# Ordering of the GpSimd constant setup and of the window-row copies into the second key stack

A Trainium2 kernel in raw Bass, reviewed for correctness before it was run.

## The reference

~~~python
import numpy as np
import jax
import jax.numpy as jnp
def _softmax(x, axis=-1):
    return jax.nn.softmax(x, axis=axis)
def _gelu(x):
    return jax.nn.gelu(x, approximate=True)
def _silu(x):
    return jax.nn.silu(x)
def _sigmoid(x):
    return jax.nn.sigmoid(x)
def _layernorm(x, axis=-1, eps=1e-05):
    m = jnp.mean(x, axis=axis, keepdims=True)
    v = jnp.var(x, axis=axis, keepdims=True)
    return (x - m) / jnp.sqrt(v + eps)
def _scatter_add(tgt, idx, src, axis=0):
    return tgt.at[idx].add(src)
def _segment_sum(src, seg, n):
    return jax.ops.segment_sum(src, seg, n)
kernel_name = 'mk_seq_postln_d1_jaxref_r4_eec7fc'
def setup_inputs(seed: int=0):
    np.random.seed(seed)
    _w = jnp.asarray
    def _L0_attn_setup():
        import jax, jax.numpy as jnp
        import numpy as np
        B, T, C = (2, 512, 256)
        N_HEAD = 16
        HEAD_DIM = C // N_HEAD
        ATTN_MODE = 'local'
        LOCAL_ATTN_CTX = 64
        def build_mask(n, attn_mode, local_attn_ctx):
            i = jnp.arange(n)[:, None]
            j = jnp.arange(n)[None, :]
            causal = j <= i
            if attn_mode == 'all':
                return causal
            if attn_mode == 'local':
                return causal & (j >= i - local_attn_ctx)
            if attn_mode == 'strided':
                return causal & (j % local_attn_ctx == 0)
            raise ValueError(attn_mode)
        key = jax.random.key(seed)
        k1, k2, k3 = jax.random.split(key, 3)
        s = 0.02
        return {'x': jax.random.normal(k1, (B, T, C), dtype=jnp.float32), 'W_attn': jax.random.normal(k2, (C, 3 * C), dtype=jnp.float32) * s, 'b_attn': jnp.zeros((3 * C,), dtype=jnp.float32), 'W_proj': jax.random.normal(k3, (C, C), dtype=jnp.float32) * s, 'b_proj': jnp.zeros((C,), dtype=jnp.float32)}
    _L0_attn_in = _L0_attn_setup()
    def _L0_ffn_setup():
        import jax, jax.numpy as jnp
        import numpy as np
        LN_EPS = 1e-12
        key = jax.random.key(seed)
        ks = jax.random.split(key, 8)
        B, S, H, I, E = (4, 512, 256, 1024, 8)
        sH = 1.0 / np.sqrt(H)
        sI = 1.0 / np.sqrt(I)
        return {'hidden_states': jax.random.normal(ks[0], (B, S, H), dtype=jnp.float32), 'Wr': jax.random.uniform(ks[1], (E, H), jnp.float32, -sH, sH), 'W1': jax.random.uniform(ks[2], (E, H, I), jnp.float32, -sH, sH), 'b1': jax.random.uniform(ks[3], (E, I), jnp.float32, -sH, sH), 'Wo': jax.random.uniform(ks[4], (I, H), jnp.float32, -sI, sI), 'bo': jax.random.uniform(ks[5], (H,), jnp.float32, -sI, sI), 'gamma': jnp.ones((H,), jnp.float32), 'beta': jnp.zeros((H,), jnp.float32)}
    _L0_ffn_in = _L0_ffn_setup()
    _d = {'L0_attn_x': _L0_attn_in['x'], 'L0_attn_W_attn': _L0_attn_in['W_attn'], 'L0_attn_b_attn': _L0_attn_in['b_attn'], 'L0_attn_W_proj': _L0_attn_in['W_proj'], 'L0_attn_b_proj': _L0_attn_in['b_proj'], 'L0_ffn_Wr': _L0_ffn_in['Wr'], 'L0_ffn_W1': _L0_ffn_in['W1'], 'L0_ffn_b1': _L0_ffn_in['b1'], 'L0_ffn_Wo': _L0_ffn_in['Wo'], 'L0_ffn_bo': _L0_ffn_in['bo'], 'L0_ffn_gamma': _L0_ffn_in['gamma'], 'L0_ffn_beta': _L0_ffn_in['beta']}
    _x0 = _d['L0_attn_x']
    _d['L0_attn_x'] = jax.random.normal(jax.random.fold_in(jax.random.key(seed), 1), (2, 2048, 256), dtype=_x0.dtype)
    del _x0
    return _d
def reference(L0_attn_x, L0_attn_W_attn, L0_attn_b_attn, L0_attn_W_proj, L0_attn_b_proj, L0_ffn_Wr, L0_ffn_W1, L0_ffn_b1, L0_ffn_Wo, L0_ffn_bo, L0_ffn_gamma, L0_ffn_beta):
    def _L0_attn_ref(x, W_attn, b_attn, W_proj, b_proj):
        import jax, jax.numpy as jnp
        import numpy as np
        B, T, C = (2, 512, 256)
        N_HEAD = 16
        HEAD_DIM = C // N_HEAD
        ATTN_MODE = 'local'
        LOCAL_ATTN_CTX = 64
        def build_mask(n, attn_mode, local_attn_ctx):
            i = jnp.arange(n)[:, None]
            j = jnp.arange(n)[None, :]
            causal = j <= i
            if attn_mode == 'all':
                return causal
            if attn_mode == 'local':
                return causal & (j >= i - local_attn_ctx)
            if attn_mode == 'strided':
                return causal & (j % local_attn_ctx == 0)
            raise ValueError(attn_mode)
        b, t, c = x.shape
        qkv = x @ W_attn + b_attn
        q, k, v = jnp.split(qkv, 3, axis=-1)
        def heads(a):
            return a.reshape(b, t, N_HEAD, HEAD_DIM).transpose(0, 2, 1, 3)
        q, k, v = (heads(q), heads(k), heads(v))
        scale = 1.0 / np.sqrt(HEAD_DIM)
        scores = jnp.einsum('bhtd,bhsd->bhts', q, k) * scale
        mask = build_mask(t, ATTN_MODE, LOCAL_ATTN_CTX)
        scores = jnp.where(mask[None, None], scores, -jnp.inf)
        attn = jax.nn.softmax(scores, axis=-1)
        out = jnp.einsum('bhts,bhsd->bhtd', attn, v)
        out = out.transpose(0, 2, 1, 3).reshape(b, t, c)
        return out @ W_proj + b_proj
    def _L0_ffn_ref(hidden_states, Wr, W1, b1, Wo, bo, gamma, beta):
        import jax, jax.numpy as jnp
        import numpy as np
        LN_EPS = 1e-12
        B, S, H = hidden_states.shape
        E = Wr.shape[0]
        x = hidden_states.reshape(-1, H)
        router_logits = x @ Wr.T
        expert_idx = jnp.argmax(jax.nn.softmax(router_logits, axis=-1), axis=-1)
        inter = jnp.zeros((x.shape[0], W1.shape[2]), dtype=x.dtype)
        for e in range(E):
            mask = (expert_idx == e)[:, None].astype(x.dtype)
            inter = inter + mask * jax.nn.gelu(x @ W1[e] + b1[e], approximate=False)
        y = inter @ Wo + bo + x
        mu = jnp.mean(y, axis=-1, keepdims=True)
        var = jnp.mean(jnp.square(y - mu), axis=-1, keepdims=True)
        out = (y - mu) * jax.lax.rsqrt(var + LN_EPS) * gamma + beta
        return out.reshape(B, S, H)
    x = L0_attn_x
    x = _layernorm(x + _L0_attn_ref(x, L0_attn_W_attn, L0_attn_b_attn, L0_attn_W_proj, L0_attn_b_proj), axis=-1)
    x = _layernorm(x + _L0_ffn_ref(x, L0_ffn_Wr, L0_ffn_W1, L0_ffn_b1, L0_ffn_Wo, L0_ffn_bo, L0_ffn_gamma, L0_ffn_beta), axis=-1)
    return x
_drawn_inputs = setup_inputs
def setup_inputs(seed=0):
    import zlib
    import numpy as np
    out = dict(_drawn_inputs(seed))
    spreads = {'L0_attn_b_attn': (0.0, 0.1),
     'L0_attn_b_proj': (0.0, 0.1),
     'L0_ffn_gamma': (1.0, 0.2),
     'L0_ffn_beta': (0.0, 0.1)}
    factors = {'L0_attn_W_attn': 3.177, 'L0_ffn_b1': 8.0, 'L0_ffn_bo': 5.907}
    for name, (base, spread) in spreads.items():
        noise = np.random.default_rng([zlib.crc32(name.encode()), seed]).standard_normal(out[name].shape)
        drawn = base * np.exp(spread * noise) if base else spread * noise
        out[name] = jnp.asarray(drawn.astype(out[name].dtype))
    for name, factor in factors.items():
        out[name] = (out[name] * factor).astype(out[name].dtype)
    return out
~~~

## The kernel before

This version failed with a data race:

~~~text
RaceCondition: Serialization hazard (Pool instruction with Q7 core 6 writing SBUF partitions 96-111 then Pool instruction with Q7 core 0 writing SBUF partitions 96-111): the earlier instruction is Pool instruction #62 and engine Pool is only synchronized with Pool instructions through #51 when the current instruction issues; two Q7 cores both reading, or both writing, the same 16 SBUF partitions at the same time can corrupt data and hang the Pool engine (seen on trn2 hardware). Make the Pool engine wait for the earlier instruction's completion before it issues the current one.
Earlier instruction:
I-2738 :  PL Memset out=[dt.float32@eps_ffn_set:[[1, 128], [1, 1]]] mode=Const constant=730643660 
Current instruction:
I-2746 :  PL TensorCopy out=[dt.float16@ks1_set+786432:[[8192, 32], [1024, 4], [256, 2], [1, 128]]] in=[dt.float16@probs_set+393728:[[4096, 32], [1, 1024]]] 
~~~

Parts that the change does not touch are left out, as marked.

~~~python
import concourse.bass as bass
from concourse import mybir
from contextlib import ExitStack
def attention_then_routed_ffn(
    nc: bass.Bass,
    x: bass.AP,
    w_attn: bass.AP,
    b_attn: bass.AP,
    w_proj: bass.AP,
    b_proj: bass.AP,
    w_router: bass.AP,
    w1: bass.AP,
    b1: bass.AP,
    w_out: bass.AP,
    b_out: bass.AP,
    gamma: bass.AP,
    beta: bass.AP,
    out: bass.AP,
):
    f32, f16, bf16 = mybir.dt.float32, mybir.dt.float16, mybir.dt.bfloat16
    i32 = mybir.dt.int32
    ALU = mybir.AluOpType
    ACT = mybir.ActivationFunctionType
    AX = mybir.AxisListType
    P = 128
    B, T, C = x.shape
    E, _, I = w1.shape
    N = B * T
    HEADS = 16
    HD = C // HEADS
    BLK = 64
    SCALE = float(HD) ** -0.5
    TILES = N // P
    SEQ = T // P
    CC = C // P
    PAIRS = HEADS // 2
    STRIPS = PAIRS // CC
    UNITS_T = CC * 2
    STACK = 3 * HD
    MROWS = STACK + BLK
    ALIGNED = 2 * STACK
    LEAD = 4
    VRING = 4
    VW = 3 * HD
    IC = I // P
    HALF = P // 2
    MIXED = E // 2
    SLOT_TILES = TILES + MIXED
    ENTRIES = TILES + 2 * MIXED
    SOURCES = 3 * E
    WHOLE = (N - E * (P - 1)) // P
    REGION = N + P
    SLOTS = E * REGION + E * P
    W_UP = 64.0
    W_DOWN = 1.0 / W_UP
    DEN = 1.0 / 256
    EPS_OUTER, EPS_FFN = 1e-5, 1e-12
    ONE, MASKED = 32768.0, -65504.0
    SHUT = -1e30
    ROW = C + 1
    NO_TOKEN = 1 << 20
    UNITS = E * CC
# ... lines 63 to 66 left out
    slots = nc.dram_tensor("slots", [SLOTS, ROW], f32, kind="Internal").ap()
    qk_s = nc.dram_tensor("qk_s", [2, TILES // 2, P, 3, CC, 2 * P], f16, kind="Internal").ap()
    PARTS = ((0, 0, 1), (0, 1, 0))
# ... lines 70 to 73 left out
    with ctx:
        def sb(name, shape, dt):
            return ctx.enter_context(nc.sbuf_tensor(name, shape, dt))
        def sem(name):
            return ctx.enter_context(nc.semaphore(name))
# ... lines 79 to 112 left out
        XRING = 9
# ... lines 114 to 126 left out
        ident_w = stage[0:BLK, 2 * P:4 * P]
        last_rows = stage[ALIGNED:P, 4 * P:4 * P + 2 * PAIRS * P].rearrange("p (b i c n) -> p b i c n", b=2, i=STRIPS, c=CC)
        rden = sb("rden", [P, BLK], f32)
        rden_hi = sb("rden_hi", [P, BLK], f16)
# ... lines 131 to 211 left out
        ps = ctx.enter_context(nc.psum_tensor("ps", [P, 8, 512], f32))
# ... lines 213 to 243 left out
        disp_st = [sem(f"disp_st{k}") for k in range(2)]
        consts_done, consts_step, masks_done, zeros_done, less_step = sem("consts_done"), sem("consts_step"), sem("masks_done"), sem("zeros_done"), sem("less_step")
        ident_done, bqk_clear = sem("ident_done"), sem("bqk_clear")
        last_done = sem("last_done")
        window_done = [sem(f"window_done{k}") for k in range(2)]
        whi_done, wlo_done, bqkl_done = sem("whi_done"), sem("wlo_done"), sem("bqkl_done")
        centre_step, turned_out, bias_done, lb_done = sem("centre_step"), sem("turned_out"), sem("bias_done"), sem("lb_done")
# ... lines 251 to 279 left out
        QK_LOADS, ATTN_LOADS, SMALL_LOADS, FFN_LOADS = 2, 3, 2, 4
        QK_STORES, ROW_STORES = 6, 3
        N_CONSTS = 1
# ... lines 283 to 288 left out
        FIRST, LAST = -LEAD, TILES + 2
# ... lines 290 to 297 left out
        WO_AT, WO_PIECES = 8, 4
        def wo_piece(it):
            n = it - WO_AT
            return slice(n * IC // WO_PIECES, (n + 1) * IC // WO_PIECES) if 0 <= n < WO_PIECES else None
        def window_rows(k, b, e, t):
            return ks[k][ALIGNED:P, b, :, :].rearrange("r (i e m) (t n) -> r i e m t n", e=2, m=CC, t=2)[:, :, e, :, t, :]
        def first_block(t, b):
# ... lines 305 to 332 left out
                sp.dma_start(ks[k][1:ALIGNED:2, :, :, :].rearrange("p b h n -> p (b h) n"),
                             mask_w[STACK:ALIGNED, :].unsqueeze(1).broadcast_to([ALIGNED - STACK, 2 * HEADS, 2 * P]))\
                    .then_inc(rows_st[k], 16)
            sp.wait_ge(zeros_done, 1)
            sp.wait_ge(masks_done, 1)
            constant_rows(0)
            def stack_sources(g):
                return (qk_s[w, g].rearrange("(h d) j m n -> (d j) h m n", d=HD) for w in range(2))
            def windows(g, m, new):
                k = g % 2
                dst = ks[k][0:ALIGNED:2, 0, :, :].rearrange("r (h m) n -> r h m n", m=CC)[:, :, m, :]
                sp.dma_start(dst[:, :, BLK:2 * P], new[:, :, m, 0:2 * P - BLK]).then_inc(stack_ld[k], 16)
                if g > 0:
                    prev = qk_s[1, g - 1].rearrange("(h d) j m n -> (d j) h m n", d=HD)
                    sp.dma_start(dst[:, :, 0:BLK], prev[:, :, m, 2 * P - BLK:2 * P]).then_inc(stack_ld[k], 16)
            def stacks_begin(g):
                k = g % 2
                sp.wait_ge(qk_st[k], 16 * QK_STORES * (g // 2 + 1))
                wait(sp, st_done, 4 * (2 * g - 2))
                q, new = stack_sources(g)
                sp.dma_start(qs[k][0:ALIGNED:2, :, :].rearrange("r (h m) n -> r h (m n)", m=CC),
                             q.rearrange("r h m n -> r h (m n)")).then_inc(stack_ld[k], 16)
                windows(g, 0, new)
            def stacks_end(g):
                k = g % 2
                q, new = stack_sources(g)
                windows(g, 1, new)
                sp.dma_start(ks[k][0:ALIGNED:2, 1, :, :].rearrange("r (h m) n -> r h (m n)", m=CC),
                             new.rearrange("r h m n -> r h (m n)")).then_inc(stack_ld[k], 16)
            for it in range(FIRST, LAST + 1):
                m = it
                if a_tile(m):
                    sp.wait_ge(v_out, m + 1)
                    wait(sp, pv_done, 4 * (m - VRING) + 4)
                    sp.dma_start(v_even[m % VRING][BLK:P, :, :], v_odd[m % VRING][0:BLK, :, :])\
                        .then_inc(vtop_ld[m % 2], 16)
                    if a_tile(m + 1):
                        wait(sp, pv_done, 4 * (m + 1 - VRING) + 4)
                        sp.dma_start(v_even[(m + 1) % VRING][0:BLK, :, :], v_odd[m % VRING][BLK:P, :, :])\
                            .then_inc(vlow_ld[(m + 1) % 2], 16)
                if it % 2 == 0 and a_tile(it + 2):
                    stacks_begin((it + 2) // 2)
                    if it < 0:
                        stacks_end((it + 2) // 2)
                if it % 2 == 1 and it > 0 and a_tile(it + 1):
                    stacks_end((it + 1) // 2)
                n = it
                if a_tile(n):
                    cols = slice(n % 2 * I // 2, (n % 2 + 1) * I // 2)
                    wait(sp, w1l_done, n - 1)
                    sp.dma_start(w1_in[:, cols], w1_units[n // 2][:, cols]).then_inc(w1_ld[n % 2], 16)
                n = it + LEAD + 2
                if a_tile(n) and n > 2:
                    wait(sp, xT_done, n - 2)
                    wait(sp, y_done, n + 1 - XRING)
                    if 6 <= n < XRING:
                        sp.wait_ge(wlo_done, 2)
                    sp.dma_start(xin[n % XRING], x_rows[n]).then_inc(xin_ld[n % 3], 16)
                if it == FIRST + 2:
                    constant_rows(1)
                if it == 2:
                    sp.dma_start(slots[E * REGION:SLOTS, :].rearrange("(j p) c -> p j c", p=P),
                                 fill[:, :].unsqueeze(1).broadcast_to([P, E, ROW])).then_inc(fill_st, 16)
                if it == 4:
                    sp.dma_start(wo_in, w_out.rearrange("(k p) n -> p k n", p=P)).then_inc(ffn_w_ld, 16)
                    for dst, src in ((bo, b_out), (gam[:, :], gamma), (bet, beta)):
                        sp.dma_start(dst, src.unsqueeze(0).broadcast_to([P, C])).then_inc(ffn_w_ld, 16)
                n = it + LEAD
                if n % 2 == 1 and a_tile(n):
                    g = n // 2
                    for part in range(2):
                        sp.wait_ge(qkl_done if part else qkh_done, n + 1)
                        for w in range(2):
                            for term in range(3):
                                if PARTS[w][term] == part:
                                    sp.dma_start(qk_s[w, g, :, term, :, :].rearrange("p m n -> p (m n)"),
                                                 qk[g % 2][part][:, w, :, :].rearrange("p m n -> p (m n)"))\
                                        .then_inc(qk_st[g % 2], 16)
            sp.wait_ge(bases_known, 1)
            for k in range(2):
                sp.wait_ge(disp_st[k], 16 * TILES // 2)
            def rows_of(dst, t, first, last, landing):
                n = P // len(entries(t))
                for k, entry in enumerate(entries(t)):
                    at = sp.value_load(base[0:1, entry:entry + 1], min_val=0, max_val=SLOTS - n)
                    sp.dma_start(dst[k * n:(k + 1) * n, :], slots[bass.ds(at, n), first:last]).then_inc(landing, 16)
            rows_of(xa[0], 0, 0, C, xa_ld[0])
            rows_of(xa[1], 1, 0, C, xa_ld[1])
            rows_of(xr[0], 0, 0, C, xr_ld[0])
            sp.wait_ge(sT_done, 1)
            rows_of(xa[0], 2, 0, C, xa_ld[0])
            for j in range(SLOT_TILES):
                p, t = j % 2, j + 3
                if t == WHOLE:
                    sp.wait_ge(fill_st, 16)
                    sp.wait_ge(pad_st, 16 * E)
                if t == TILES:
                    sp.wait_ge(bases_known, 2)
                if t < SLOT_TILES:
                    sp.wait_ge(sT_done, t - 1)
                    rows_of(xa[1 - p], t, 0, C, xa_ld[1 - p])
                if j + 1 < SLOT_TILES:
                    wait(sp, x_past_done, j)
                    rows_of(xr[1 - p], j + 1, 0, C, xr_ld[1 - p])
                wait(sp, number_out, j - 1)
                rows_of(token[p], j, C - 1, ROW, token_ld[p])
                e = j - 4
                if 0 <= e < E:
                    at = sp.value_load(pad_at[0:1, e:e + 1], min_val=0, max_val=SLOTS - P)
                    sp.dma_start(slots[bass.ds(at, P), :], fill[:, :]).then_inc(pad_st, 16)
            sp.wait_ge(out_st[0], 16 * ((SLOT_TILES + 1) // 2))
            sp.wait_ge(out_st[1], 16 * (SLOT_TILES // 2))
        @block.gpsimd
        def _(pool):
            step = [0]
            def link(ins):
                step[0] += 1
                ins.then_inc(consts_step, 1)
                pool.wait_ge(consts_step, step[0])
            nc.gpsimd.memset(ones16[:, :], 1.0)
            link(nc.gpsimd.memset(ident[:, :], 0.0))
            nc.gpsimd.affine_select(out=ident[:, :], in_=ident[:, :], compare_op=ALU.not_equal, fill=1.0,
                                    base=0, pattern=[[-1, P]], channel_multiplier=1).then_inc(ident_done, 1)
            nc.gpsimd.memset(bqk[:, :], 0.0).then_inc(bqk_clear, 1)
            pool.wait_ge(bqk_clear, 1)
            link(nc.gpsimd.memset(mask_w, 0.0))
            for sign, base in ((1, STACK), (-1, BLK - STACK)):
                link(nc.gpsimd.affine_select(
                    out=mask_w.rearrange("p (t k) -> p t k", k=P), in_=mask_w.rearrange("p (t k) -> p t k", k=P),
                    compare_op=ALU.is_ge, fill=MASKED, base=base, pattern=[[0, 2], [sign, P]], channel_multiplier=-sign))
            link(nc.gpsimd.memset(ident_w, 0.0))
            link(nc.gpsimd.affine_select(
                out=ident_w.rearrange("p (t k) -> p t k", k=BLK), in_=ident_w.rearrange("p (t k) -> p t k", k=BLK),
                compare_op=ALU.not_equal, fill=ONE, base=0, pattern=[[0, 4], [-1, BLK]], channel_multiplier=1))
            nc.gpsimd.memset(zero[:, :], 0.0).then_inc(masks_done, 1)
            pool.wait_ge(masks_done, 1)
            link(nc.gpsimd.affine_select(out=mask_w[ALIGNED:P, 0:P], in_=mask_w[ALIGNED:P, 0:P], compare_op=ALU.is_ge,
                                         fill=0.0, base=MROWS - ALIGNED - 1, pattern=[[0, P]], channel_multiplier=-1))
            for b in range(2):
                link(nc.gpsimd.tensor_copy(
                    last_rows[:, b, :, :, :],
                    mask_w[ALIGNED:P, 0:P].unsqueeze(1).unsqueeze(1).broadcast_to([P - ALIGNED, STRIPS, CC, P])))
                link(nc.gpsimd.affine_select(
                    out=last_rows[:, b, :, :, :], in_=last_rows[:, b, :, :, :], compare_op=ALU.not_equal, fill=-ONE,
                    base=ALIGNED - MROWS - STRIPS * b, pattern=[[-1, STRIPS], [-2 * STRIPS, CC], [0, P]],
                    channel_multiplier=1))
            nc.gpsimd.memset(zero[:, :], 0.0).then_inc(last_done, 1)
            pool.wait_ge(last_done, 1)
            link(nc.gpsimd.tensor_copy(ident_b[:, :], ident[:, :]))
            link(nc.gpsimd.memset(shut[:, :], 0.0))
            link(nc.gpsimd.memset(shut[:, 0:BLK], SHUT))
            for k in range(2):
                link(nc.gpsimd.memset(mx[k][:, :], 0.0))
                for e in range(2):
                    r = slice(BLK * e, BLK * e + BLK)
                    link(nc.gpsimd.affine_select(
                        out=mx[k][r, 0:MROWS - ALIGNED], in_=mx[k][r, 0:MROWS - ALIGNED], compare_op=ALU.not_equal,
                        fill=ONE * ONE, base=STACK - ALIGNED, pattern=[[-1, MROWS - ALIGNED]], channel_multiplier=1))
            link(nc.gpsimd.memset(fill[:, :], 0.0))
            link(nc.gpsimd.memset(fill[:, C:ROW], float(NO_TOKEN)))
            link(nc.gpsimd.memset(sel[:, :, :], DEN))
            link(nc.gpsimd.affine_select(out=sel[:, :, :], in_=sel[:, :, :], compare_op=ALU.is_ge, fill=0.0,
                                         base=0, pattern=[[-4, 2 * UNITS_T], [1, 32]], channel_multiplier=0))
            link(nc.gpsimd.affine_select(out=sel[:, :, :], in_=sel[:, :, :], compare_op=ALU.is_ge, fill=0.0,
                                         base=3, pattern=[[4, 2 * UNITS_T], [-1, 32]], channel_multiplier=0))
            link(nc.gpsimd.memset(spread[:, :, :], 0.0))
            for u in range(UNITS_T):
                for part in range(2):
                    link(nc.gpsimd.affine_select(
                        out=spread[:, u, :].rearrange("p (i e d) -> p i e d", e=2, d=HD),
                        in_=spread[:, u, :].rearrange("p (i e d) -> p i e d", e=2, d=HD),
                        compare_op=ALU.not_equal, fill=W_DOWN * DEN, base=-8 * u - part,
                        pattern=[[-32, STRIPS], [-4, 2], [0, HD]], channel_multiplier=1))
            for k in range(VRING):
                nc.gpsimd.memset(v_odd[k][:, :, :], 0.0)
            nc.gpsimd.memset(v_even[0][:, :, :], 0.0)
            link(nc.gpsimd.memset(ones_b[:, :], 1.0))
            link(nc.gpsimd.affine_select(out=before[:, :], in_=ones_b[:, :], compare_op=ALU.is_ge, fill=0.0,
                                         base=-1, pattern=[[1, P]], channel_multiplier=-1))
            for k in range(2):
                nc.gpsimd.iota(row[k][:, C:ROW], pattern=[[0, 1]], base=k * P, channel_multiplier=1,
                               allow_small_or_imprecise_dtypes=True)
            for start in (place[1][:, 1, :], region_at[:, :], begin[:, 0:E]):
                nc.gpsimd.iota(start, pattern=[[REGION, E]], base=0, channel_multiplier=0,
                               allow_small_or_imprecise_dtypes=True)
            nc.gpsimd.iota(desc[:, :], pattern=[[-1, E]], base=E, channel_multiplier=0,
                           allow_small_or_imprecise_dtypes=True)
            nc.gpsimd.memset(ones_e[:, :], 1.0)
            for const, value in ((two_tiles, 2.0 * P), (power, -0.5), (eps_outer, EPS_OUTER), (eps_ffn, EPS_FFN)):
                nc.gpsimd.memset(const[:, :], value)
            nc.gpsimd.memset(begin[:, SOURCES:SOURCES + 1], float(E * REGION))
            nc.gpsimd.memset(upto_s[:, 0:1], 0.0)
            def count_up(out, pattern, base=0):
                return nc.gpsimd.iota(out, pattern=pattern, base=base, channel_multiplier=0,
                                      allow_small_or_imprecise_dtypes=True)
            count_up(thresholds[:, :, :], [[0, E], [HALF, 2 * TILES + 1]])
            count_up(run_no[:, :], [[1, TILES]])
            count_up(half_no[:, :], [[1, 2 * MIXED]], TILES)
            count_up(half_up[:, :].rearrange("p (t h) -> p t h", h=2), [[1, MIXED], [1, 2]])
            count_up(second[:, :].rearrange("p (t h) -> p t h", h=2), [[0, MIXED], [HALF, 2]]).then_inc(consts_done, 1)
            for b in range(2):
                for e, t in ((0, 0), (0, 1), (1, 0), (1, 1)):
                    last = nc.gpsimd.tensor_copy(window_rows(1, b, e, t), last_rows[:, b, :, :, :])
                last.then_inc(window_done[1], 1)
            pool.wait_ge(attn_w_ld, 16 * ATTN_LOADS)
            for it in range(FIRST, LAST + 1):
                n = it - 3
                if a_tile(n):
                    apart(pool)
                    wait(pool, number_done, n - 1)
                    pool.wait_ge(slot_done, n + 1)
                    pool.wait_ge(x1_done, n + 1)
                    nc.gpsimd.indirect_dma_start(
                        out=slots, out_offset=bass.IndirectOffsetOnAxis(ap=slot_of[n % 2][:, :], axis=0),
                        in_=row[n % 2][:, :], in_offset=None, bounds_check=SLOTS - 1, oob_is_err=False)\
                        .then_inc(disp_st[n % 2], 16)
                n = it - 2
                if a_tile(n):
                    pool.wait_ge(mv_done, n + 1)
                    wait(pool, x1_done, n)
                    nc.gpsimd.tensor_tensor(less_mean[:, :], zero[:, :], meanvar[:, 0:1], ALU.subtract)
                    nc.gpsimd.tensor_tensor(veps[:, :], meanvar[:, 1:2], eps_outer[:, :], ALU.add)\
                        .then_inc(veps_done, 1)
                    pool.wait_ge(veps_done, n + 1)
                    nc.gpsimd.tensor_tensor(rstd[:, :], veps[:, :], power[:, :], ALU.pow).then_inc(rstd_done, 1)
                    pool.wait_ge(rstd_done, n + 1)
                    nc.gpsimd.tensor_tensor(shift_by[:, :], less_mean[:, :], rstd[:, :], ALU.mult)\
                        .then_inc(shift_done, 1)
                n = it - 1
                if a_tile(n):
                    if n == 0:
                        pool.wait_ge(bias_done, 1)
                    pool.wait_ge(xT_done, n + 1)
                    nc.gpsimd.tensor_tensor(xin[n % XRING], xin[n % XRING], bp[:, :], ALU.add).then_inc(xrb_done, 1)
                n = it - 2
                if a_tile(n) and n >= 2:
                    wait(pool, disp_st[n % 2], 16 * (n // 2))
                    wait(pool, number_done, n - 2)
                    nc.gpsimd.tensor_tensor(row[n % 2][:, C:ROW], row[n % 2][:, C:ROW], two_tiles[:, :], ALU.add)\
                        .then_inc(number_done, 1)
                n = it - 1
                if a_tile(n):
                    pool.wait_ge(att_done, n + 1)
                    wait(pool, proj_done, n)
                    nc.gpsimd.tensor_copy(attT[0][:, :, :], att[:, :, :]).then_inc(ah_done, 1)
                    pool.wait_ge(ah_done, n + 1)
                    nc.gpsimd.tensor_tensor(attT[1][:, :, :], att[:, :, :], attT[0][:, :, :], ALU.subtract)\
                        .then_inc(al_done, 1)
            pool.wait_ge(ffn_w_ld, 16 * FFN_LOADS)
            def body3(j, p, load, up, down, norm, emit):
                if down:
                    pool.wait_ge(xr_ld[p], 16 * landed(j))
                    wait(pool, y2_done, j - 1)
                    wait(pool, z_done, j - 1)
                    nc.gpsimd.tensor_tensor(x_past[p], xr[p].unsqueeze(1).broadcast_to([P, 2, C]), past_bias[:, :, :], ALU.add)\
                        .then_inc(x_past_done, 1)
                if norm:
                    pool.wait_ge(mva_done, j)
                    wait(pool, z_done, j - 1)
                    nc.gpsimd.tensor_tensor(ve_a[:, :], mv_a[:, 1:2], eps_ffn[:, :], ALU.add)\
                        .then_inc(vea_done, 1)
                    pool.wait_ge(vea_done, j)
                    nc.gpsimd.tensor_tensor(rs_a[:, :], ve_a[:, :], power[:, :], ALU.pow)\
                        .then_inc(rsa_done, 1)
                if emit:
                    apart(pool)
                    pool.wait_ge(fin_done, j - 1)
                    pool.wait_ge(number_out, j - 1)
                    nc.gpsimd.indirect_dma_start(
                        out=out_rows, out_offset=bass.IndirectOffsetOnAxis(ap=token_i[p][:, :], axis=0),
                        in_=fin[p], in_offset=None, bounds_check=N - 1, oob_is_err=False)\
                        .then_inc(out_st[p], 16)
                if norm:
                    pool.wait_ge(mvb_done, j)
                    wait(pool, fin_done, j - 1)
                    nc.gpsimd.tensor_tensor(ve_b[:, :], mv_b[:, 1:2], eps_outer[:, :], ALU.add)\
                        .then_inc(veb_done, 1)
                    pool.wait_ge(veb_done, j)
                    nc.gpsimd.tensor_tensor(rs_b[:, :], ve_b[:, :], power[:, :], ALU.pow)\
                        .then_inc(rsb_done, 1)
            walk_slots(body3)
        @block.scalar
        def _(act):
            act.dma_start(wr_in[:, :], w_router).then_inc(small_ld, 16)
            act.dma_start(b1_in[:, :], b1.rearrange("e (k p) -> (e k) p", p=P)).then_inc(small_ld, 16)
            act.wait_ge(qk_w_ld, 16 * QK_LOADS)
            nc.scalar.activation(wa[0][:, :, 0:2 * C], wa_in[:, :, 0:2 * C], ACT.Copy, scale=W_UP).then_inc(whi_done, 1)
            act.wait_ge(bqk_clear, 1)
            nc.scalar.activation(bqk[0:1, :], bqk_in[:, :], ACT.Copy, scale=W_UP).then_inc(whi_done, 1)
            for it in range(FIRST, LAST + 1):
                def exps(step):
                    u = unit(step)[2]
                    if it == step == 0:
                        for k in range(2):
                            act.wait_ge(rows_st[k], 16 * ROW_STORES)
                    act.wait_ge(st_done, 4 * it + step + 1)
                    wait(act, pv_done, 4 * it + step - 3)
                    nc.scalar.activation(probs[:, u, :, :, :], ps_t[step].rearrange("p (i e q) -> p i e q", i=STRIPS, e=2),
                                         ACT.Exp, scale=SCALE).then_inc(exp_done, 1)
                def maxima_rows(b):
                    q = qs[it // 2 % 2][ALIGNED:P, :, it % 2 * P + b * BLK:it % 2 * P + b * BLK + BLK]
                    nc.scalar.activation(q.rearrange("p (i h) n -> p i h n", i=STRIPS),
                                         ps_mx.rearrange("p e m n -> p (e m) n").unsqueeze(1)
                                         .broadcast_to([P - ALIGNED, STRIPS, 2 * CC, BLK]),
                                         ACT.Copy, scale=1.0 / ONE).then_inc(mxT_out, 1)
                new, old = it + LEAD, it - 2
                for t in turned(it):
                    act.wait_ge(xT_done, t + 1)
                    wait(act, v_done, t - 3)
                    nc.scalar.activation(xT[t % 4][0][:, :, :], ps_x(t), ACT.Copy).then_inc(xh_done, 1)
                if it == FIRST + 1:
                    act.wait_ge(v_w_ld, 16)
                    nc.scalar.activation(wa[0][:, :, 2 * C:3 * C], wa_in[:, :, 2 * C:3 * C], ACT.Copy, scale=W_UP)\
                        .then_inc(whi_done, 1)
                if it == FIRST + 2:
                    act.wait_ge(setupT_done, 1)
                    ps_wrT = ps[:, 1, 0:CC * E].rearrange("p (k e) -> p k e", k=CC)
                    nc.scalar.activation(wa[0][:, :, 3 * C:3 * C + E], ps_wrT, ACT.Copy, scale=W_UP)
                    nc.scalar.activation(wrT[:, :, :], ps_wrT, ACT.Copy)
                    nc.scalar.activation(b1T[:, :], ps[:, 1, P:P + E * IC], ACT.Copy).then_inc(setupT_out, 1)
                if it == FIRST + 3:
                    act.wait_ge(setupT_done, 3)
                    nc.scalar.activation(wp[0][:, :, C:C + E], ps_wr, ACT.Copy, scale=W_UP)
                    act.wait_ge(attn_w_ld, 16 * ATTN_LOADS)
                    nc.scalar.activation(wp[0][:, :, 0:C], wp_in, ACT.Copy, scale=W_UP).then_inc(whi_done, 1)
                if wo_piece(it):
                    act.wait_ge(ffn_w_ld, 16 * FFN_LOADS)
                    nc.scalar.activation(wo[0][:, wo_piece(it), :], wo_in[:, wo_piece(it), :], ACT.Copy, scale=W_UP)\
                        .then_inc(whi_done, 1)
                if a_tile(it + 1):
                    m = it + 1
                    act.wait_ge(v_done, m + 1)
                    if m == 0:
                        act.wait_ge(consts_done, N_CONSTS)
                    wait(act, pv_done, 4 * (m - VRING) + 4)
                    wait(act, vtop_ld[m % 2], 16 * ((m - VRING) // 2 + 1))
                    wait(act, vlow_ld[(m + 1) % 2], 16 * ((m - VRING) // 2 + 1))
                    nc.scalar.activation(
                        v_odd[m % VRING][:, :, :].rearrange("p s (e d) -> p s e d", d=HD)[:, :, 0:3:2, :],
                        ps_v[:, 0:C].rearrange("p (s e d) -> p s e d", e=2, d=HD), ACT.Copy).then_inc(v_out, 1)
                cur = a_tile(it)
                if cur:
                    act.wait_ge(mxT_done, it + 1)
                    maxima_rows(0)
                    maxima_rows(1)
                if cur:
                    exps(0)
                n = it - 1
                if a_tile(n):
                    act.wait_ge(rdenT_done, n + 1)
                    wait(act, att_done, n)
                    nc.scalar.activation(rdenT[:, :, :], ps_rden, ACT.Copy).then_inc(rdenT_out, 1)
                if cur:
                    exps(1)
                if a_tile(new):
                    act.wait_ge(qk_done, new + 1)
                    wait(act, qk_st[new // 2 % 2], 16 * QK_STORES * (new // 4))
                    nc.scalar.activation(qk[new // 2 % 2][0][:, :, :, new % 2 * P:new % 2 * P + P].rearrange("p w m t -> p (w m) t"),
                                         ps_qk(new).rearrange("p w m t -> p (w m) t"), ACT.Copy, scale=W_DOWN)\
                        .then_inc(qkh_done, 1)
                if it == FIRST + 1:
                    act.wait_ge(last_done, 1)
                    for e, t in ((0, 0), (0, 1), (1, 0), (1, 1)):
                        last = nc.scalar.activation(window_rows(0, 0, e, t), last_rows[:, 0, :, :, :], ACT.Copy)
                    last.then_inc(window_done[0], 1)
                if a_tile(old):
                    act.wait_ge(y_done, old + 1)
                    act.wait_ge(shift_done, old + 1)
                    wait(act, disp_st[old % 2], 16 * (old // 2))
                    nc.scalar.activation(row[old % 2][:, 0:C], y[:, :], ACT.Identity, bias=shift_by[:, :], scale=rstd[:, :])\
                        .then_inc(x1_done, 1)
                if cur:
                    exps(2)
                    exps(3)
                    piece, cols = it // 2, slice(it % 2 * I // 2, (it % 2 + 1) * I // 2)
                    act.wait_ge(w1_ld[it % 2], 16 * (it // 2 + 1))
                    nc.scalar.activation(w1s[0][:, piece, cols], w1_in[:, cols], ACT.Copy, scale=W_UP)\
                        .then_inc(w1h_done, 1)
            def body3(j, p, load, up, down, norm, emit):
                if load:
                    act.wait_ge(sT_done, j + 3)
                    wait(act, h_done, 2 * j + 2)
                    nc.scalar.activation(sT[p][0][:, :, :], ps_sx[p], ACT.Copy).then_inc(sh_done, 1)
                if up:
                    if j + 1 == TILES:
                        act.wait_ge(slots_known, 2)
                    owners = [act.value_load(expert[0:1, n:n + 1], min_val=0, max_val=E - 1) for n in entries(j + 1)]
                    width = P // len(owners)
                    wait(act, hl_done, 2 * j)
                    for half in range(2):
                        act.wait_ge(h_done, 2 * j + 3 + half)
                        ics = range(half * IC // 2, (half + 1) * IC // 2)
                        for ic in ics:
                            col = (ic % (IC // 2)) * P
                            for n, e in enumerate(owners):
                                last = nc.scalar.activation(
                                    g[1 - p][:, ic, n * width:(n + 1) * width],
                                    ps_h[1 - p][:, half, col + n * width:col + (n + 1) * width], ACT.Gelu,
                                    bias=b1T[:, bass.ds(e * IC + ic, 1)], scale=W_DOWN)
                        last.then_inc(g_done, 1)
                        act.wait_ge(g_done, 2 * j + 3 + half)
                        wait(act, ffn_done, j)
                        nc.scalar.activation(h[1 - p][0][:, ics[0]:ics[-1] + 1, :],
                                             g[1 - p][:, ics[0]:ics[-1] + 1, :], ACT.Copy).then_inc(hh_done, 1)
# ... lines 737 to 740 left out
        def _(dve):
# ... lines 742 to 758 left out
            for it in range(FIRST, LAST + 1):
# ... lines 760 to 857 left out
                if it == FIRST + 1:
                    dve.wait_ge(last_done, 1)
                    for e, t in ((0, 0), (0, 1), (1, 0), (1, 1)):
                        last = nc.vector.tensor_copy(window_rows(0, 1, e, t), last_rows[:, 1, :, :, :])
                    last.then_inc(window_done[0], 1)
                    dve.wait_ge(whi_done, 3)
                    for k in range(CC):
# ... lines 865 to 997 left out
        def _(pe):
# ... lines 999 to 1010 left out
            for it in range(FIRST, LAST + 1):
                def scores(step):
# ... lines 1013 to 1018 left out
                    if it in (0, 2) and step == 0:
                        pe.wait_ge(rows_st[it // 2], 16 * ROW_STORES)
                        pe.wait_ge(window_done[it // 2], 2)
                    if step in (1, 3):
                        wait(pe, exp_done, 4 * (it - 1) + (2 if step == 1 else 3))
# ... lines 1024 to 1191 left out
            TURNS, AHEAD = 17, 3
# ... lines 1193 to 1243 left out
_INS = ['L0_attn_x', 'L0_attn_W_attn', 'L0_attn_b_attn', 'L0_attn_W_proj', 'L0_attn_b_proj', 'L0_ffn_Wr',
        'L0_ffn_W1', 'L0_ffn_b1', 'L0_ffn_Wo', 'L0_ffn_bo', 'L0_ffn_gamma', 'L0_ffn_beta']
_OUTS = [((2, 2048, 256), 'float32')]
def kernel(**inputs):
# ... lines 1248 to 1253 left out
    for name in _INS:
        a = _np.ascontiguousarray(inputs[name])
        arrays[f"in_{name}_dram"] = a
        args.append(nc.dram_tensor(f"in_{name}_dram", a.shape, _mybir.dt.from_np(a.dtype), kind="ExternalInput").ap())
    for i, (shape, dtype) in enumerate(_OUTS):
        dt = _mybir.dt.from_np(_np.dtype(dtype))
        args.append(nc.dram_tensor(f"out_{i}_dram", shape, dt, kind="ExternalOutput").ap())
# ... lines 1261 to 1265 left out
~~~

## The change

The GpSimd setup ends by filling partitions 96–127 of `ks[1]` with constant mask and selector rows taken from the staging area. These copies start at partition 96, so different Q7 cores serve those partitions than in the full-height constant writes before them. The change makes GpSimd wait for the constants to complete, then chains the eight copies one after another with `link` and `window_done[1]`. The main loop therefore starts with no setup copy in flight, and TensorE still sees two increments of `window_done[1]`.

~~~diff
--- before.py
+++ after.py
@@ -529,12 +529,14 @@
             count_up(run_no[:, :], [[1, TILES]])
             count_up(half_no[:, :], [[1, 2 * MIXED]], TILES)
             count_up(half_up[:, :].rearrange("p (t h) -> p t h", h=2), [[1, MIXED], [1, 2]])
             count_up(second[:, :].rearrange("p (t h) -> p t h", h=2), [[0, MIXED], [HALF, 2]]).then_inc(consts_done, 1)
+            pool.wait_ge(consts_done, N_CONSTS)
             for b in range(2):
-                for e, t in ((0, 0), (0, 1), (1, 0), (1, 1)):
-                    last = nc.gpsimd.tensor_copy(window_rows(1, b, e, t), last_rows[:, b, :, :, :])
-                last.then_inc(window_done[1], 1)
+                for e, t in ((0, 0), (0, 1), (1, 0)):
+                    link(nc.gpsimd.tensor_copy(window_rows(1, b, e, t), last_rows[:, b, :, :, :]))
+                nc.gpsimd.tensor_copy(window_rows(1, b, 1, 1), last_rows[:, b, :, :, :]).then_inc(window_done[1], 1)
+                pool.wait_ge(window_done[1], b + 1)
             pool.wait_ge(attn_w_ld, 16 * ATTN_LOADS)
             for it in range(FIRST, LAST + 1):
                 n = it - 3
                 if a_tile(n):
~~~

## The check

The check is the build for the chip, then a run in the instruction-level simulator with its race detector on. The run must end, and the outputs must be finite and agree with the reference within bounds. The ways it can end:

A. it passes
B. a data race: two accesses to the same memory (SBUF, PSUM or DRAM) that nothing orders, a PSUM bank conflict among them
C. a semaphore race: a wait that different increments can meet, or an increment or clear that is not ordered with a wait and can change what the wait sees
D. deadlock or hang: instructions wait on each other for ever, whether the build finds the cycle, the simulator stops, or the run times out
E. NaN or inf turns up in an output or on the way
F. wrong values: finite, but they differ from the reference by more than the check allows
G. a read of memory that was never written or still holds another tile's data, or an access out of bounds
H. the build refuses the kernel: no space, an operand or instruction that the hardware rules do not allow, or a check of the builder such as low-precision accumulation
I. the chip stops the program with an error

## The review, before the run

**The reported hazard.** Instruction #51 is the linked `before` select. Counting on from it, #62 is the `eps_ffn` memset, and the last `count_up(second…)` comes a few instructions later and carries `consts_done`. The new `pool.wait_ge(consts_done, N_CONSTS)` has N_CONSTS = 1 and one visible increment. It covers every earlier Pool instruction before a copy starts at partition 96. The Trainium skill's "GPSIMD Engine Reference" says that consecutive Pool instructions do not hold the Q7 cores to one another, so this wait is needed, and it suffices here.

**Among the copies.** Three copies per `b` go through `link`, which waits on `consts_step` each time. The fourth increments `window_done[1]`, followed by `wait_ge(window_done[1], b + 1)`, that is 1 and then 2. The full-height Pool work of the main loop comes after the second wait. Safe.

**Counts.** `window_done[1]` still receives two increments, and TensorE waits for 2 at `it == 2`. Only Pool increments it in the visible code. `consts_step` is private to `link`. No wait can be met by the wrong increment.

**Deadlock.** Everything Pool waits for before and among the copies is produced by Pool itself. Safe.

**Shapes.** `window_rows` gives [32, 4, 2, 128] with strides 1024, 256 and 1. The pairs (0,0), (0,1), (1,0) plus (1,1) cover all of `(e, t)`. The source `last_rows[:, b]` has the same shape. Safe.

**Destination `ks[1][96:128]`.** The stack DMAs write even rows below 96, and the visible `constant_rows` DMA writes odd rows below 96. TensorE first reads `ks[1]` at `it == 2`, behind `window_done[1] >= 2`. Safe.

**Source `last_rows`: the doubtful place.** The tool message names the source as `probs_set+393728` with a row of 4096. Since 393728 = 96·4096 + 512, `stage` lies over `probs`. `last_rows` occupies columns 512–2559 of partitions 96–127.

ScalarE later writes `probs[:, u, :, :, :]` in `exps`. Each unit holds 4·2·128 = 1024 columns, so units 0, 1 and 2 all overlap those columns. Something must order the eight Pool reads before the exponentials of tile 0.

- `exps(0)` at `it == 0` waits on `rows_st[0]` and `rows_st[1]`. These are SP DMAs, and the visible SP code takes no wait on the Pool copies before `constant_rows(1)`.
- It then waits on `st_done`. TensorE's scores at `it == 0` wait on `window_done[it // 2]`, which is `window_done[0]`: the ScalarE and VectorE copies into `ks[0]`. `window_done[1]` is not waited for until `it == 2`.
- ScalarE's `act.wait_ge(consts_done, N_CONSTS)` for `m == 0` is met by `count_up(second…)`, which Pool issues before any window copy.
- Pool's loop produces nothing until `it == 1` (`n = it - 1 = 0`: `xrb_done`, `ah_done`). Its first results cannot carry the order back to tile 0.

For `k = 0` the chain is complete: ScalarE's own copies and VectorE's pass through `window_done[0]` and `st_done`. For `k = 1` there is none. All four `exps` of tiles 0 and 1 may run with Pool's reads unordered before them. Chaining the copies orders Pool only against itself. Even if the copies finish long before in simulated time, the detector judges by synchronisation: its message says which Pool instruction the engine is "synchronized with … through".

The earlier version stopped at the first window copy, so this write after read was not reached. A `wait_ge(window_done[1], 2)` on ScalarE before the first `exps` would close it. Only left-out TensorE, VectorE or SP lines could already do so, and the visible `it in (0, 2)` wait makes that unlikely.

**Numerics and uninitialised reads.** The copied values do not change. `last_rows` is fully written under `link` before `last_done`.

**Least trust:** reuse of the `probs` storage by `exps` at `it == 0` while Pool may still be reading `last_rows`.

A 0.15, B 0.77, C 0.01, D 0.02, E 0.01, F 0.02, G 0.01, H 0.01, I 0.00

Forecast: B

## The result

The version failed with a data race.

~~~text
RaceCondition: Single-core race (core 0)
WRITE(probs) without proper synchronization with prior op READ(probs) which is Pool instruction #73, but this WRITE is only synchronized with Pool instructions through #69.
Prior Instruction I-2753 :  PL TensorCopy wait:S[consts_step]>=39 out=[dt.float16@ks1_set+787072:[[8192, 32], [1024, 4], [256, 2], [1, 128]]] in=[dt.float16@probs_set+393728:[[4096, 32], [1, 1024]]]  update:S[window_done1]++1
Current Instruction I-4322 : ACT Activation wait:S[st_done]>=1 out=[dt.float32@probs_set:[[2048, 128], [1, 512]]] in=[dt.float32@ps_set+2048:[[4096, 128], [1, 512]], 0, 0.25, 0] func=ActivationFunctionType.Exp  update:S[exp_done]++1
~~~

## The repair

A later version passed the same check. Against the failing version:

~~~diff
--- before.py
+++ after.py
@@ -621,18 +621,19 @@
             nc.scalar.activation(wa[0][:, :, 0:2 * C], wa_in[:, :, 0:2 * C], ACT.Copy, scale=W_UP).then_inc(whi_done, 1)
             act.wait_ge(bqk_clear, 1)
             nc.scalar.activation(bqk[0:1, :], bqk_in[:, :], ACT.Copy, scale=W_UP).then_inc(whi_done, 1)
             for it in range(FIRST, LAST + 1):
                 def exps(step):
                     u = unit(step)[2]
                     if it == step == 0:
                         for k in range(2):
                             act.wait_ge(rows_st[k], 16 * ROW_STORES)
+                            act.wait_ge(window_done[k], 2)
                     act.wait_ge(st_done, 4 * it + step + 1)
                     wait(act, pv_done, 4 * it + step - 3)
                     nc.scalar.activation(probs[:, u, :, :, :], ps_t[step].rearrange("p (i e q) -> p i e q", i=STRIPS, e=2),
                                          ACT.Exp, scale=SCALE).then_inc(exp_done, 1)
                 def maxima_rows(b):
                     q = qs[it // 2 % 2][ALIGNED:P, :, it % 2 * P + b * BLK:it % 2 * P + b * BLK + BLK]
                     nc.scalar.activation(q.rearrange("p (i h) n -> p i h n", i=STRIPS),
                                          ps_mx.rearrange("p e m n -> p (e m) n").unsqueeze(1)
                                          .broadcast_to([P - ALIGNED, STRIPS, 2 * CC, BLK]),
~~~

## Why

**The shared storage.** The tool names the source of the copies as `probs_set+393728` in float16 with a row of 4096. Since 393728 = 96·4096 + 512, `last_rows` lies inside the storage of `probs`, on partitions 96–127 from float16 column 512. The `b = 0` half is columns 512–1535 and the `b = 1` half is 1536–2559.

The current instruction writes `[[2048, 128], [1, 512]]` in float32 from offset 0. That is float16 columns 0–1023 on all partitions, so it overlaps the `b = 0` half in columns 512–1023.

**The two instructions.** The earlier message gives `eps_ffn` as #62. Next come the memsets of `begin` and `upto_s` (#63, #64) and five `count_up` calls (#65 to #69). #69 is the one that increments `consts_done`. The linked copies of `b = 0` are #70 to #72, and #73 is `window_rows(1, 0, 1, 1)`.

The output offset agrees: 787072 − 96·8192 = 640 = 512 + 128, which is `e = 1`, `t = 1`, `b = 0`. #74 onwards read the `b = 1` half, which this write does not touch, so #73 is the last conflicting read.

The current instruction waits for `st_done >= 1`. From `4 * it + step + 1` it is `exps(0)` at `it == 0`.

**What orders them.** Nothing does. ScalarE's last visible knowledge of Pool is `act.wait_ge(consts_done, N_CONSTS)`, in the trip with `m == 0`, that is `it == -1`. The increment of #69 meets it, which is exactly the "through #69" of the message.

At `it == 0`, `exps` adds `rows_st`, which SP's DMAs increment, and `st_done`. TensorE waits at that trip for `window_done[0]`, which ScalarE's and VectorE's copies raise. In the visible lines it waits for `window_done[1]` only at `it == 2`.

The changed lines order Pool's copies after the constants and after one another, and the check got past the earlier Pool message. They add no wait on any other engine. The missing order was already in the version before, whose check stopped at the first copy.

**The repair.** The loop in `exps` runs over `k` and adds `act.wait_ge(window_done[k], 2)`. The line does its work for `k = 1`. #73 raises the semaphore to 1 and the last copy of `b = 1` raises it to 2. `link` completes the copies before each of these, so the value 2 means that all eight reads have ended.

The wait stands once, in the first call of `exps`. ScalarE's program order carries it to all later calls. This is a real order between reader and writer, not a way to quiet the check, and the later version passed.

For `k = 0` the wait has no part in the reported conflict. In the visible lines, ScalarE's own copies and VectorE's are waited for by TensorE before its first scores.

**Not settled.** The message speaks of missing synchronisation. It does not show whether the write and the reads overlapped in simulated time.

## On a chip

The fault can do harm on a chip: the Trainium skill's "Trainium Architecture — The Big Picture" says that engines run in parallel and that unsynchronised access to the same memory is a real hazard. By the code, an exponential Whether the timing would let that happen is not run.

## The review in hindsight

The review was right in letter, place and cause. The step that decided it was decoding `probs_set+393728` as 96·4096 + 512, which shows that `last_rows` shares the storage of `probs`. It then went through the waits that could carry Pool's order to `exps(0)` and found that `consts_done` is raised just before the first window copy and that `window_done[1]` is not waited for until `it == 2`. The remedy it named, a ScalarE wait for `window_done[1]` to reach 2 before the first `exps`, is the effective part of the repair.

The unit size holds too. "Each unit holds 4·2·128 = 1024 columns" counts 128 float16 columns per strip and side. The tool shows 512 float32 elements, which with 4·2 leaves 64 each. The byte extent is the same, so the claimed overlap stands.

## What to carry to other kernels

When a setup tensor lies in storage that the main loop later overwrites, list every engine that reads it during setup, and find for each a wait, on the writer or passed on to it, that cannot be met before all of those reads have ended. A semaphore raised just before the reads does not count, nor does the completion of a sibling copy on another engine that does not itself wait for those reads. When a race report is fixed by ordering one engine against itself, check the same instructions against the other engines: the first report can hide the next one.
